# A change to a kernel

A Trainium2 kernel in Tile. Each change is traced through the code before it is run; then its result is given, and at the end why.

## The inputs

The reference program's inputs, by name, type and shape:

~~~text
x: float32 [8, 512, 256]
ctx_768: float32 [8, 512, 192]
g_xattn: float32 [1]
g_ffn: float32 [1]
L0_xattn_Wq: float32 [256, 256]
L0_xattn_bq: float32 [256]
L0_xattn_Wk: float32 [192, 256]
L0_xattn_bk: float32 [256]
L0_xattn_Wv: float32 [192, 256]
L0_xattn_bv: float32 [256]
L0_xattn_Wo: float32 [256, 256]
L0_xattn_bo: float32 [256]
L0_ffn_gate_weight: float32 [8, 256]
L0_ffn_w1: float32 [8, 1024, 256]
L0_ffn_b1: float32 [8, 1024]
L0_ffn_w2: float32 [8, 256, 1024]
L0_ffn_b2: float32 [8, 256]
~~~

## The kernel

This version passes the check below.

~~~python
from contextlib import ExitStack
import numpy as np
import concourse.bass as bass
import concourse.tile as tile
from concourse import mybir
from concourse._compat import with_exitstack
from concourse.masks import make_identity
F32 = mybir.dt.float32
F32R = mybir.dt.float32r
I32 = mybir.dt.int32
AF = mybir.ActivationFunctionType
ALU = mybir.AluOpType
AX = mybir.AxisListType
PSUM = bass.MemoryType.PSUM
DRAM = bass.MemoryType.DRAM
B, S, D, CK = 8, 512, 256, 192
NH, DH = 16, 16
E, H = 8, 1024
P = 128
NT = B * S
NTT = NT // P
KTH = 4 * 256 * 6
SCALE = DH ** -0.5
CLAMP = 10000.0
def f32(ap):
    return ap.bitcast(F32)
@with_exitstack
def gated_block(ctx, tc, x, ctxT, gx, gf, Wq, bq, Wk, bk, Wv, bv, Wo, bo, gwT, w1T, b1T, w2T, b2, out):
    nc = tc.nc
    pe, act, dve, pool, sp = nc.tensor, nc.scalar, nc.vector, nc.gpsimd, nc.sync
    cst = ctx.enter_context(tc.tile_pool(name="cst", bufs=1))
    drp = ctx.enter_context(tc.tile_pool(name="drp", bufs=1, space=DRAM))
    def ctile(shape, dt, name):
        return cst.tile(shape, dt, name=name, tag=name)
    ident = ctile([P, P], F32, "ident")
    make_identity(nc, ident)
    ones = ctile([P, P], F32, "ones")
    pool.memset(ones, 1.0)
    logits = ctile([P, NTT, E], F32, "logits")
    gates = ctile([P, NTT, E], F32, "gates")
    b1s = ctile([P, E, H // P], F32, "b1s")
    sp.dma_start(b1s, b1T)
    b2b = ctile([P, E, D], F32, "b2b")
    pool.dma_start(b2b, b2.rearrange("(o e) d -> o e d", o=1).broadcast_to([P, E, D]))
    tg = ctile([P, 2], F32, "tg")
    graw = ctile([P, 2], F32, "graw")
    sp.dma_start(graw[:, 0:1], gx.rearrange("(o e) -> o e", o=1).broadcast_to([P, 1]))
    sp.dma_start(graw[:, 1:2], gf.rearrange("(o e) -> o e", o=1).broadcast_to([P, 1]))
    act.activation(tg, graw, AF.Tanh)
    x1d = drp.tile([NT, D], F32, name="x1d")
    xhd = drp.tile([P, 2, NT], F32, name="xhd")
    xld = drp.tile([P, 2, NT], F32, name="xld")
    with ExitStack() as actx:
        wp = actx.enter_context(tc.tile_pool(name="wp", bufs=1))
        p1 = actx.enter_context(tc.tile_pool(name="p1", bufs=1))
        p2 = actx.enter_context(tc.tile_pool(name="p2", bufs=2))
        dr2 = actx.enter_context(tc.tile_pool(name="dr2", bufs=2, space=DRAM))
        ps_s = actx.enter_context(tc.tile_pool(name="ps_s", bufs=2, space=PSUM))
        ps_m = actx.enter_context(tc.tile_pool(name="ps_m", bufs=3, space=PSUM))
        ps_o = actx.enter_context(tc.tile_pool(name="ps_o", bufs=1, space=PSUM))
        def wtile(shape, dt, name):
            return wp.tile(shape, dt, name=name, tag=name)
        def split_w(raw, shape, name):
            hi, lo = wtile(shape, F32R, name + "h"), wtile(shape, F32R, name + "l")
            dve.tensor_copy(hi, raw)
            dve.tensor_tensor(lo, raw, f32(hi), ALU.subtract)
            return hi, lo
        def load_w(src, name):
            raw = p1.tile([P, 2, D], F32, name=name + "r", tag="wraw", bufs=2)
            act.dma_start(raw, src.rearrange("(c p) n -> p c n", p=P))
            return split_w(raw, [P, 2, D], name)
        def load_kv(src, name):
            raw = p1.tile([P, 2, D], F32, name=name + "r", tag="wraw", bufs=2)
            act.dma_start(raw[:, 0, :], src[0:P])
            act.dma_start(raw[0:64, 1, :], src[P:CK])
            act.dma_start(raw[64:P, 1, :], src[P:CK])
            hi, lo = split_w(raw, [P, 2, D], name)
            dve.memset(f32(lo)[64:P, 1, :], 0.0)
            return hi, lo
        NB = 2
        qs = [wtile([100, 8, S], F32R, f"qs{i}") for i in range(NB)]
        ks = [wtile([100, 4, S], F32R, f"ks{i}") for i in range(NB)]
        vs = [wtile([P, 4, NH, 32], F32, f"vs{i}") for i in range(2)]
        mxall = wtile([P, 2 * B, 32], F32, "mxall")
        def layernorm(src, name):
            st = p2.tile([P, 4, 6], F32, name="st" + name, tag="st")
            mv = p2.tile([P, 4, 2], F32, name="mv" + name, tag="mv")
            for t in range(4):
                dve.bn_stats(st[:, t, :], src[:, t, :])
            for t in range(4):
                dve.bn_aggr(mv[:, t, :], st[:, t, :])
            v = p2.tile([P, 4], F32, name="v" + name, tag="v")
            r = p2.tile([P, 4], F32, name="r" + name, tag="r")
            u = p2.tile([P, 4], F32, name="u" + name, tag="u")
            nm = p2.tile([P, 4], F32, name="nm" + name, tag="nm")
            dve.tensor_scalar(v, mv[:, :, 1], 1e-5, None, ALU.add)
            sh = p2.tile([P, 4], I32, name="sh" + name, tag="sh")
            dve.tensor_scalar(sh, v.bitcast(I32), 1, None, ALU.logical_shift_right)
            dve.tensor_scalar(r.bitcast(I32), sh, -1.0, 1597463007.0, ALU.mult, ALU.add)
            for _ in range(3):
                pool.tensor_tensor(u, r, r, ALU.mult)
                pool.tensor_tensor(u, u, v, ALU.mult)
                pool.tensor_scalar(u, u, -0.5, 1.5, ALU.mult, ALU.add)
                pool.tensor_tensor(r, r, u, ALU.mult)
            pool.tensor_tensor(nm, mv[:, :, 0], r, ALU.mult)
            pool.tensor_scalar(nm, nm, -1.0, None, ALU.mult)
            xn = p1.tile([P, 4, D], F32, name="xn" + name, tag="xn")
            for t in range(4):
                act.activation(xn[:, t, :], src[:, t, :], AF.Identity, bias=nm[:, t : t + 1], scale=r[:, t : t + 1])
            return xn
        def transposed(xn, name):
            hi = p1.tile([P, 2, S], F32R, name="h" + name, tag="xth")
            lo = p1.tile([P, 2, S], F32R, name="l" + name, tag="xtl")
            for c in range(2):
                pt = ps_m.tile([P, S], F32, name=f"pt{name}{c}", tag="m")
                for t in range(4):
                    pe.transpose(pt[:, t * P : (t + 1) * P], xn[:, t, c * P : (c + 1) * P], ident)
                act.copy(hi[:, c, :], pt)
                dve.tensor_tensor(lo[:, c, :], pt, f32(hi[:, c, :]), ALU.subtract)
            return hi, lo
        def load(b):
            xb = p2.tile([P, 4, D], F32, name=f"x{b}", tag="x", bufs=3)
            sp.dma_start(xb, x[b].rearrange("(t p) d -> p t d", p=P))
            c0 = p1.tile([P, S], F32, name=f"c0{b}", tag="c0")
            c1 = p1.tile([P, S], F32, name=f"c1{b}", tag="c1")
            sp.dma_start(c0, ctxT[b, 0:P])
            sp.dma_start(c1[0:64], ctxT[b, P:CK])
            sp.dma_start(c1[64:P], ctxT[b, P:CK])
            return xb, c0, c1
        def front(b, raw):
            xb, c0, c1 = raw
            c0h = p1.tile([P, S], F32R, name=f"c0h{b}", tag="c0h")
            c0l = p1.tile([P, S], F32R, name=f"c0l{b}", tag="c0l")
            c1x = p1.tile([P, S], F32R, name=f"c1x{b}", tag="c1x")
            pool.tensor_copy(c0h, c0)
            pool.tensor_tensor(c0l, c0, f32(c0h), ALU.subtract)
            pool.tensor_copy(c1x, c1)
            pool.tensor_tensor(c1x[64:P], c1[64:P], f32(c1x[64:P]), ALU.subtract)
            xn = layernorm(xb, f"a{b}")
            xth, xtl = transposed(xn, f"xt{b}")
            qd = dr2.tile([2, 4, 2, 3, 16, S], F32, name=f"qd{b}", tag="qd")
            kd = dr2.tile([2, 4, 2, 3, 16, S], F32, name=f"kd{b}", tag="kd")
            for m in range(2):
                ms = slice(m * P, (m + 1) * P)
                pq = ps_m.tile([P, S], F32, name=f"pq{b}{m}", tag="m")
                terms = [(w[:, c, ms], xt[:, c, :]) for c in range(2) for w, xt in ((wqh, xth), (wql, xth), (wqh, xtl))]
                for i, (w, xt) in enumerate(terms):
                    pe.matmul(pq, w, xt, start=i == 0, stop=i == len(terms) - 1)
                pk = ps_m.tile([P, S], F32, name=f"pk{b}{m}", tag="m")
                terms = [(wkh[:, 0, ms], c0h), (wkl[:, 0, ms], c0h), (wkh[:, 0, ms], c0l), (wkh[:, 1, ms], c1x), (wkl[:, 1, ms], c1x)]
                for i, (w, xt) in enumerate(terms):
                    pe.matmul(pk, w, xt, start=i == 0, stop=i == len(terms) - 1)
                for ps, bias, d, pieces, nm in ((pq, bqs, qd, (0, 1, 0), "q"), (pk, bks, kd, (0, 0, 1), "k")):
                    hl = p1.tile([P, 2, S], F32R, name=f"{nm}hl{b}{m}", tag=nm + "hl")
                    act.activation(hl[:, 0, :], ps, AF.Identity, bias=bias[:, m : m + 1])
                    dve.scalar_tensor_tensor(hl[:, 1, :], ps, bias[:, m : m + 1], f32(hl[:, 0, :]), ALU.add, ALU.subtract)
                    for r, piece in enumerate(pieces):
                        sp.dma_start(d[m, :, :, r].rearrange("i par d n -> (i par) d n"), f32(hl[:, piece, :]))
            vt = vs[b % 2]
            for t2 in range(2):
                pv = ps_m.tile([P, 2, D], F32, name=f"pv{b}{t2}", tag="m")
                for tt in range(2):
                    ts_ = slice((2 * t2 + tt) * P, (2 * t2 + tt + 1) * P)
                    terms = [(c0h[:, ts_], wvh[:, 0, :]), (c0h[:, ts_], wvl[:, 0, :]), (c0l[:, ts_], wvh[:, 0, :]), (c1x[:, ts_], wvh[:, 1, :]), (c1x[:, ts_], wvl[:, 1, :])]
                    for i, (l, r_) in enumerate(terms):
                        pe.matmul(pv[:, tt, :], l, r_, start=i == 0, stop=i == len(terms) - 1)
                for tt in range(2):
                    dve.tensor_tensor(
                        vt[:, 2 * t2 + tt, :, 0:16],
                        pv[:, tt, :].rearrange("p (h d) -> p h d", d=16),
                        bvb.rearrange("p (h d) -> p h d", d=16),
                        ALU.add,
                    )
            return qd, kd
        def maxima(b, c, qd, kd):
            n = (2 * b + c) % NB
            q, k = qs[n], ks[n]
            for par in range(2):
                sp.dma_start(
                    f32(q)[par * 48 : par * 48 + 48, par * 4 : par * 4 + 4, :],
                    qd[c, :, par].rearrange("i r d n -> (r d) i n"),
                )
            sp.dma_start(f32(k)[0:96], kd[c].rearrange("i par r d n -> (par r d) i n"))
            mx = mxall[:, n_half(b, c), :].rearrange("p (h t) -> p h t", t=4)
            for hd in range(8):
                for t in range(4):
                    pm = ps_m.tile([P, S], F32, name=f"pm{b}{c}{hd}{t}", tag="m")
                    pe.matmul(pm, q[0:96, hd, t * P : (t + 1) * P], k[0:96, hd % 4, :], start=True, stop=True)
                    dve.tensor_reduce(mx[:, hd, t : t + 1], pm, AX.X, ALU.max)
            pt = ps_m.tile([32, P], F32, name=f"pmt{b}{c}", tag="m")
            pe.transpose(pt, mx.rearrange("p h t -> p (h t)"), ident)
            mh = p2.tile([32, P], F32R, name=f"mh{b}{c}", tag="mh")
            ml = p2.tile([32, P], F32R, name=f"ml{b}{c}", tag="ml")
            act.mul(mh, pt, -1.0)
            dve.scalar_tensor_tensor(ml, pt, -1.0, f32(mh), ALU.mult, ALU.subtract)
            for par in range(2):
                for i, mm in enumerate((mh, ml)):
                    row = 96 + 2 * par + i
                    sp.dma_start(
                        f32(q)[row : row + 1, par * 4 : par * 4 + 4, :].rearrange("o h (t n) -> o (h t) n", n=P),
                        f32(mm)[par * 16 : par * 16 + 16],
                    )
        def n_half(b, c):
            return 2 * b + c
        def scores(b, c, od):
            n = (2 * b + c) % NB
            q, k = qs[n], ks[n]
            vt = vs[b % 2]
            for par in range(2):
                po = ps_o.tile([P, S], F32, name=f"po{b}{c}{par}", tag="o")
                for kt in range(4):
                    pr = p2.tile([P, 4, S], F32, name=f"pr{b}{c}{par}{kt}", tag="pr", bufs=3)
                    for i2 in range(2):
                        pss = ps_s.tile([P, 2, S], F32, name=f"pss{b}{c}{par}{kt}{i2}", tag="s")
                        for i in range(2):
                            pe.matmul(
                                pss[:, i, :],
                                k[0:100, 2 * i2 + i, kt * P : (kt + 1) * P],
                                q[0:100, par * 4 + 2 * i2 + i, :],
                                start=True,
                                stop=True,
                            )
                        act.activation(pr[:, 2 * i2 : 2 * i2 + 2, :], pss, AF.Exp, scale=SCALE)
                    for i in range(4):
                        pe.matmul(
                            po[32 * i : 32 * i + 32, :],
                            vt[:, kt, 8 * c + 2 * i + par, :],
                            pr[:, i, :],
                            start=kt == 0,
                            stop=kt == 3,
                        )
                osb = p2.tile([P, S], F32, name=f"osb{b}{c}{par}", tag="osb")
                act.copy(osb, po)
                sp.dma_start(od[c, :, par], osb)
        def tail(b, od, xb):
            sm = p2.tile([P, 64], F32, name=f"sm{b}", tag="sm")
            sp.dma_start(sm, od[:, :, :, 16, :].rearrange("c i par (s n) -> (c i par) s n", n=64))
            dve.reciprocal(sm, sm)
            rd = dr2.tile([2, 8, S], F32, name=f"rd{b}", tag="rd")
            sp.dma_start(rd.rearrange("c m (s n) -> (c m s) n", n=64), sm)
            oc = p1.tile([P, 2, S], F32, name=f"oc{b}", tag="oc")
            rc = p1.tile([P, 2, S], F32, name=f"rc{b}", tag="rc")
            for c in range(2):
                sp.dma_start(oc[:, c, :], od[c, :, :, 0:16, :].rearrange("i par d n -> (i par) d n"))
                sp.dma_start(rc[:, c, :], rd[c].rearrange("m (o n) -> m o n", o=1).broadcast_to([8, 16, S]))
            pool.tensor_tensor(oc, oc, rc, ALU.mult)
            oh = p1.tile([P, 2, S], F32R, name=f"oh{b}", tag="oh")
            ol = p1.tile([P, 2, S], F32R, name=f"ol{b}", tag="rc")
            act.copy(oh, oc)
            pool.tensor_tensor(ol, oc, f32(oh), ALU.subtract)
            for t in range(4):
                pool.tensor_tensor(xb[:, t, :], xb[:, t, :], tgbo, ALU.add)
            for t2 in range(2):
                pp = ps_m.tile([P, 2, D], F32, name=f"pp{b}{t2}", tag="m")
                for tt in range(2):
                    ts_ = slice((2 * t2 + tt) * P, (2 * t2 + tt + 1) * P)
                    terms = [(l[:, c, ts_], w[:, c, :]) for c in range(2) for l, w in ((oh, woh), (oh, wol), (ol, woh))]
                    for i, (l, w) in enumerate(terms):
                        pe.matmul(pp[:, tt, :], l, w, start=i == 0, stop=i == len(terms) - 1)
                dve.scalar_tensor_tensor(
                    xb[:, 2 * t2 : 2 * t2 + 2, :], pp, tg[:, 0:1], xb[:, 2 * t2 : 2 * t2 + 2, :], ALU.mult, ALU.add
                )
            sp.dma_start(x1d[b * S : (b + 1) * S].rearrange("(t p) d -> p t d", p=P), xb)
            xn2 = layernorm(xb, f"f{b}")
            x2h, x2l = transposed(xn2, f"x2{b}")
            sp.dma_start(xhd[:, :, b * S : (b + 1) * S], f32(x2h))
            sp.dma_start(xld[:, :, b * S : (b + 1) * S], f32(x2l))
            pg = ps_m.tile([P, 4, E], F32, name=f"pg{b}", tag="m")
            for t in range(4):
                ts_ = slice(t * P, (t + 1) * P)
                terms = [(l[:, c, ts_], w[:, c, :]) for c in range(2) for l, w in ((x2h, gwh), (x2h, gwl), (x2l, gwh))]
                for i, (l, w) in enumerate(terms):
                    pe.matmul(pg[:, t, :], l, w, start=i == 0, stop=i == len(terms) - 1)
            dve.tensor_copy(logits[:, 4 * b : 4 * b + 4, :], pg)
        raw = load(0)
        wqh, wql = load_w(Wq, "wq")
        wkh, wkl = load_kv(Wk, "wk")
        bqs, bks = wtile([P, 2], F32, "bqs"), wtile([P, 2], F32, "bks")
        act.dma_start(bqs, bq.rearrange("(c p) -> p c", p=P))
        act.dma_start(bks, bk.rearrange("(c p) -> p c", p=P))
        wvh, wvl = load_kv(Wv, "wv")
        woh, wol = load_w(Wo, "wo")
        graw_w = wtile([P, 2, E], F32, "gwr")
        act.dma_start(graw_w, gwT.rearrange("(c p) e -> p c e", p=P))
        gwh, gwl = split_w(graw_w, [P, 2, E], "gw")
        bvb, tgbo = wtile([P, D], F32, "bvb"), wtile([P, D], F32, "tgbo")
        pool.dma_start(bvb, bv.rearrange("(o d) -> o d", o=1).broadcast_to([P, D]))
        pool.dma_start(tgbo, bo.rearrange("(o d) -> o d", o=1).broadcast_to([P, D]))
        pool.tensor_scalar(tgbo, tgbo, tg[:, 0:1], None, ALU.mult)
        for t in qs:
            pool.memset(f32(t), 0.0)
        for t in ks:
            pool.memset(f32(t)[96:100], 1.0)
        for t in vs:
            pool.memset(t, 1.0)
        st = {}
        ods = {}
        st[0] = front(0, raw)
        raws = {0: raw}
        raws[1] = load(1)
        maxima(0, 0, *st[0])
        for h in range(2 * B):
            b, c = h // 2, h % 2
            if c == 0:
                ods[b] = dr2.tile([2, 4, 2, 32, S], F32, name=f"od{b}", tag="od")
                if b + 1 < B:
                    st[b + 1] = front(b + 1, raws[b + 1])
                    if b + 2 < B:
                        raws[b + 2] = load(b + 2)
            if h + 1 < 2 * B:
                maxima((h + 1) // 2, (h + 1) % 2, *st[(h + 1) // 2])
            scores(b, c, ods[b])
            if c == 1:
                tail(b, ods[b], raws[b][0])
    lflat = logits.rearrange("p t e -> p (t e)")
    with tc.tile_pool(name="th", bufs=1) as th, tc.tile_pool(name="thp", bufs=2, space=PSUM) as thp:
        cmp_ = th.tile([P, NTT * E], F32, name="cmp")
        cnt = th.tile([P, 1], F32, name="cnt")
        T = th.tile([P, 1], I32, name="T")
        xm = th.tile([P, 1], I32, name="xm")
        inc = th.tile([P, 1], I32, name="inc")
        f = th.tile([P, 1], I32, name="f")
        one = th.tile([P, 1], F32, name="one")
        def at_most(name):
            dve.tensor_scalar(cmp_, lflat, f.bitcast(F32), 0.0, ALU.is_lt, ALU.add, accum_out=cnt)
            pc = thp.tile([P, 1], F32, name=name, tag="pc")
            pe.matmul(pc, ones, cnt, start=True, stop=True)
            return pc
        dve.memset(f, 0)
        pc = at_most("pcs")
        dve.tensor_scalar(one, pc, KTH - 0.5, None, ALU.is_lt)
        dve.tensor_scalar(inc, one, 1.0, -1.0, ALU.mult, ALU.add)
        dve.tensor_scalar(xm, inc, -2147483648, None, ALU.bitwise_or)
        dve.tensor_scalar(T, inc, -1, -2147483648, ALU.bitwise_xor, ALU.bitwise_and)
        for bit in range(30, -1, -1):
            dve.scalar_tensor_tensor(f, T, 1 << bit, xm, ALU.bitwise_or, ALU.bitwise_xor)
            pc = at_most(f"pc{bit}")
            dve.tensor_scalar(inc, pc, KTH - 0.5, float(1 << bit), ALU.is_lt, ALU.mult)
            dve.tensor_tensor(T, T, inc, ALU.bitwise_or)
        dve.tensor_tensor(f, T, xm, ALU.bitwise_xor)
        gf_ = gates.rearrange("p t e -> p (t e)")
        dve.scalar_tensor_tensor(gf_, lflat, f.bitcast(F32), lflat, ALU.is_ge, ALU.mult)
        dve.tensor_scalar(gf_, gf_, tg[:, 1:2], None, ALU.mult)
    with ExitStack() as fctx:
        fp = fctx.enter_context(tc.tile_pool(name="fp", bufs=1))
        fw = fctx.enter_context(tc.tile_pool(name="fw", bufs=2))
        fh = fctx.enter_context(tc.tile_pool(name="fh", bufs=3))
        ps1 = fctx.enter_context(tc.tile_pool(name="ps1", bufs=3, space=PSUM))
        ps2 = fctx.enter_context(tc.tile_pool(name="ps2", bufs=1, space=PSUM))
        xh = fp.tile([P, 2, NT], F32R, name="xh")
        xl = fp.tile([P, 2, NT], F32R, name="xl")
        acc = fp.tile([P, NTT, D], F32, name="acc")
        for u in range(8):
            us = slice(u * S, (u + 1) * S)
            sp.dma_start(f32(xh)[:, :, us], xhd[:, :, us])
            sp.dma_start(f32(xl)[:, :, us], xld[:, :, us])
            act.dma_start(acc[:, 4 * u : 4 * u + 4, :], x1d[us].rearrange("(t p) d -> p t d", p=P))
        def load_expert(e):
            r1 = fw.tile([P, 2, H], F32, name=f"r1{e}", tag="r1", bufs=1)
            r2 = fw.tile([P, 8, D], F32, name=f"r2{e}", tag="r2", bufs=1)
            sp.dma_start(r1, w1T[e].rearrange("(c p) h -> p c h", p=P))
            sp.dma_start(r2, w2T[e].rearrange("(c p) d -> p c d", p=P))
            w1h = fw.tile([P, 2, H], F32R, name=f"w1h{e}", tag="w1h")
            w1l = fw.tile([P, 2, H], F32R, name=f"w1l{e}", tag="w1l")
            w2x = fw.tile([P, 8, 2, D], F32R, name=f"w2x{e}", tag="w2x")
            en = dve if e == 0 else pool
            for c in range(2):
                en.tensor_copy(w1h[:, c, :], r1[:, c, :])
                en.tensor_tensor(w1l[:, c, :], r1[:, c, :], f32(w1h[:, c, :]), ALU.subtract)
            for c in range(0, 8, 4):
                en.tensor_copy(w2x[:, c : c + 4, 0, :], r2[:, c : c + 4, :])
                en.tensor_tensor(w2x[:, c : c + 4, 1, :], r2[:, c : c + 4, :], f32(w2x[:, c : c + 4, 0, :]), ALU.subtract)
            return w1h, w1l, w2x
        for e in range(E):
            w1h, w1l, w2x = load_expert(e)
            for u in range(8):
                us = slice(u * S, (u + 1) * S)
                p2s = [ps2.tile([P, 2 * D], F32, name=f"y{e}{u}{tt}", tag=f"y{tt}") for tt in range(4)]
                for hc in range(8):
                    hs = slice(hc * P, (hc + 1) * P)
                    ph = ps1.tile([P, S], F32, name=f"ph{e}{u}{hc}", tag="ph")
                    terms = [(w[:, c, hs], xt[:, c, us]) for c in range(2) for w, xt in ((w1h, xh), (w1l, xh), (w1h, xl))]
                    for i, (w, xt) in enumerate(terms):
                        pe.matmul(ph, w, xt, start=i == 0, stop=i == len(terms) - 1)
                    hf = fh.tile([P, S], F32, name=f"hf{e}{u}{hc}", tag="hf")
                    hh = fh.tile([P, S], F32R, name=f"hh{e}{u}{hc}", tag="hh")
                    hl = fh.tile([P, S], F32R, name=f"hl{e}{u}{hc}", tag="hl")
                    act.activation(hf, ph, AF.Gelu_apprx_tanh, bias=b1s[:, e, hc : hc + 1])
                    act.copy(hh, hf)
                    dve.tensor_tensor(hl, hf, f32(hh), ALU.subtract)
                    for tt in range(4):
                        tts = slice(tt * P, (tt + 1) * P)
                        pe.matmul(p2s[tt], hh[:, tts], w2x[:, hc, :, :].rearrange("p a d -> p (a d)"), start=hc == 0, stop=False)
                        pe.matmul(p2s[tt][:, 0:D], hl[:, tts], w2x[:, hc, 0, :], start=False, stop=hc == 7)
                for tt in range(4):
                    t = 4 * u + tt
                    g = gates[:, t, e : e + 1]
                    for half in range(2):
                        dve.scalar_tensor_tensor(acc[:, t, :], p2s[tt][:, half * D : (half + 1) * D], g, acc[:, t, :], ALU.mult, ALU.add)
                    dve.scalar_tensor_tensor(acc[:, t, :], b2b[:, e, :], g, acc[:, t, :], ALU.mult, ALU.add)
                if e == E - 1:
                    sp.dma_start(out.rearrange("b (t p) d -> p (b t) d", p=P)[:, 4 * u : 4 * u + 4, :], acc[:, 4 * u : 4 * u + 4, :])
def kernel(**inputs):
    import concourse.bacc as bacc
    from concourse.bass_utils import run_bass_kernel_spmd
    a = {k: np.asarray(v) for k, v in inputs.items()}
    arrays = {
        "x": a["x"],
        "ctxT": a["ctx_768"].transpose(0, 2, 1),
        "gx": a["g_xattn"],
        "gf": a["g_ffn"],
        "Wq": a["L0_xattn_Wq"],
        "bq": a["L0_xattn_bq"],
        "Wk": a["L0_xattn_Wk"],
        "bk": a["L0_xattn_bk"],
        "Wv": a["L0_xattn_Wv"],
        "bv": a["L0_xattn_bv"],
        "Wo": a["L0_xattn_Wo"],
        "bo": a["L0_xattn_bo"],
        "gwT": a["L0_ffn_gate_weight"].T,
        "w1T": a["L0_ffn_w1"].transpose(0, 2, 1),
        "b1T": a["L0_ffn_b1"].reshape(E, H // P, P).transpose(2, 0, 1),
        "w2T": a["L0_ffn_w2"].transpose(0, 2, 1),
        "b2": a["L0_ffn_b2"],
    }
    arrays = {k: np.ascontiguousarray(v) for k, v in arrays.items()}
    nc = bacc.Bacc("TRN2", target_bir_lowering=False, num_devices=1)
    args = [nc.dram_tensor(n, v.shape, mybir.dt.from_np(v.dtype), kind="ExternalInput").ap() for n, v in arrays.items()]
    args.append(nc.dram_tensor("out", (B, S, D), F32, kind="ExternalOutput").ap())
    with tile.TileContext(nc) as tc:
        gated_block(tc, *args)
    r = run_bass_kernel_spmd(nc, [arrays], core_ids=[0])
    return r.results[0]["out"]
~~~

## The check

Each version is built for the chip and then run in the instruction-level simulator with its race detector on. The run must end, and the outputs must be finite and agree with the reference within bounds. A version can fail by a data race, a semaphore race, a deadlock, NaN or inf, wrong values, a read of memory that it has not written, or a refusal by the build. The simulator fills memory that was never written with NaN and refuses most reads of bytes that still belong to an earlier tile. Tile gives a tile its slot at its first write; tiles of one tag take their slots in the order in which the code first writes them, while other ready work may be reordered; a deadlock over slots is found when the kernel is built. The race detector takes semaphore waits and drains, with what follows from them, as order. Queue order serves between TensorE's matmuls and transposes, except in the row-tile case below; on another engine it does not order a compute instruction's write after an earlier compute instruction's read, whatever the distance. It also counts as data races, when nothing orders them, two engines on one PSUM bank and 32-partition quadrant, reads included; two matmuls from different row tiles of one tiling mode into one bank and quadrant; and two Pool instructions in which different Q7 cores both read or both write the same 16 partitions, the cores being counted from each operand's start partition. A wait on an engine's compute instruction covers its earlier compute instructions. Most reads of SBUF or PSUM bytes last written under another tensor's name are refused, padding included.

## Change 1, to the kernel above

~~~diff
--- before.py
+++ after.py
@@ -40,8 +40,6 @@
     gates = ctile([P, NTT, E], F32, "gates")
     b1s = ctile([P, E, H // P], F32, "b1s")
     sp.dma_start(b1s, b1T)
-    b2b = ctile([P, E, D], F32, "b2b")
-    pool.dma_start(b2b, b2.rearrange("(o e) d -> o e d", o=1).broadcast_to([P, E, D]))
     tg = ctile([P, 2], F32, "tg")
     graw = ctile([P, 2], F32, "graw")
     sp.dma_start(graw[:, 0:1], gx.rearrange("(o e) -> o e", o=1).broadcast_to([P, 1]))
@@ -56,7 +54,8 @@
         p2 = actx.enter_context(tc.tile_pool(name="p2", bufs=2))
         dr2 = actx.enter_context(tc.tile_pool(name="dr2", bufs=2, space=DRAM))
         ps_s = actx.enter_context(tc.tile_pool(name="ps_s", bufs=2, space=PSUM))
-        ps_m = actx.enter_context(tc.tile_pool(name="ps_m", bufs=3, space=PSUM))
+        ps_x = actx.enter_context(tc.tile_pool(name="ps_x", bufs=2, space=PSUM))
+        ps_m = actx.enter_context(tc.tile_pool(name="ps_m", bufs=1, space=PSUM))
         ps_o = actx.enter_context(tc.tile_pool(name="ps_o", bufs=1, space=PSUM))
         def wtile(shape, dt, name):
             return wp.tile(shape, dt, name=name, tag=name)
@@ -77,7 +76,7 @@
             hi, lo = split_w(raw, [P, 2, D], name)
             dve.memset(f32(lo)[64:P, 1, :], 0.0)
             return hi, lo
-        NB = 2
+        NB = 3
         qs = [wtile([100, 8, S], F32R, f"qs{i}") for i in range(NB)]
         ks = [wtile([100, 4, S], F32R, f"ks{i}") for i in range(NB)]
         vs = [wtile([P, 4, NH, 32], F32, f"vs{i}") for i in range(2)]
@@ -117,45 +116,55 @@
                     pe.transpose(pt[:, t * P : (t + 1) * P], xn[:, t, c * P : (c + 1) * P], ident)
                 act.copy(hi[:, c, :], pt)
                 dve.tensor_tensor(lo[:, c, :], pt, f32(hi[:, c, :]), ALU.subtract)
+                yield
             return hi, lo
+        FS, TS = 6, 1
+        def iter_load(b):
+            for _ in range(4):
+                yield
+            load(b)
+        xbs, qds, kds, ods, raws = {}, {}, {}, {}, {}
         def load(b):
-            xb = p2.tile([P, 4, D], F32, name=f"x{b}", tag="x", bufs=3)
+            xb = xbs[b] = p2.tile([P, 4, D], F32, name=f"x{b}", tag="x", bufs=4)
             sp.dma_start(xb, x[b].rearrange("(t p) d -> p t d", p=P))
             c0 = p1.tile([P, S], F32, name=f"c0{b}", tag="c0")
             c1 = p1.tile([P, S], F32, name=f"c1{b}", tag="c1")
             sp.dma_start(c0, ctxT[b, 0:P])
             sp.dma_start(c1[0:64], ctxT[b, P:CK])
             sp.dma_start(c1[64:P], ctxT[b, P:CK])
-            return xb, c0, c1
-        def front(b, raw):
-            xb, c0, c1 = raw
+            raws[b] = c0, c1
+        def front(b):
+            xb = xbs[b]
+            c0, c1 = raws[b]
             c0h = p1.tile([P, S], F32R, name=f"c0h{b}", tag="c0h")
             c0l = p1.tile([P, S], F32R, name=f"c0l{b}", tag="c0l")
             c1x = p1.tile([P, S], F32R, name=f"c1x{b}", tag="c1x")
+            xn = layernorm(xb, f"a{b}")
             pool.tensor_copy(c0h, c0)
             pool.tensor_tensor(c0l, c0, f32(c0h), ALU.subtract)
             pool.tensor_copy(c1x, c1)
             pool.tensor_tensor(c1x[64:P], c1[64:P], f32(c1x[64:P]), ALU.subtract)
-            xn = layernorm(xb, f"a{b}")
-            xth, xtl = transposed(xn, f"xt{b}")
-            qd = dr2.tile([2, 4, 2, 3, 16, S], F32, name=f"qd{b}", tag="qd")
-            kd = dr2.tile([2, 4, 2, 3, 16, S], F32, name=f"kd{b}", tag="kd")
+            yield
+            yield
+            xth, xtl = yield from transposed(xn, f"xt{b}")
+            qd = qds[b] = dr2.tile([2, 4, 2, 3, 16, S], F32, name=f"qd{b}", tag="qd")
+            kd = kds[b] = dr2.tile([2, 4, 2, 3, 16, S], F32, name=f"kd{b}", tag="kd")
             for m in range(2):
                 ms = slice(m * P, (m + 1) * P)
-                pq = ps_m.tile([P, S], F32, name=f"pq{b}{m}", tag="m")
-                terms = [(w[:, c, ms], xt[:, c, :]) for c in range(2) for w, xt in ((wqh, xth), (wql, xth), (wqh, xtl))]
-                for i, (w, xt) in enumerate(terms):
-                    pe.matmul(pq, w, xt, start=i == 0, stop=i == len(terms) - 1)
-                pk = ps_m.tile([P, S], F32, name=f"pk{b}{m}", tag="m")
-                terms = [(wkh[:, 0, ms], c0h), (wkl[:, 0, ms], c0h), (wkh[:, 0, ms], c0l), (wkh[:, 1, ms], c1x), (wkl[:, 1, ms], c1x)]
-                for i, (w, xt) in enumerate(terms):
-                    pe.matmul(pk, w, xt, start=i == 0, stop=i == len(terms) - 1)
-                for ps, bias, d, pieces, nm in ((pq, bqs, qd, (0, 1, 0), "q"), (pk, bks, kd, (0, 0, 1), "k")):
+                qt = [(w[:, c, ms], xt[:, c, :]) for c in range(2) for w, xt in ((wqh, xth), (wql, xth), (wqh, xtl))]
+                kt = [(wkh[:, 0, ms], c0h), (wkl[:, 0, ms], c0h), (wkh[:, 0, ms], c0l), (wkh[:, 1, ms], c1x), (wkl[:, 1, ms], c1x)]
+                for terms, bias, d, pieces, nm in ((kt, bks, kd, (0, 0, 1), "k"), (qt, bqs, qd, (0, 1, 0), "q")):
+                    ps = ps_m.tile([P, S], F32, name=f"p{nm}{b}{m}", tag="m")
+                    for i, (w, xt) in enumerate(terms):
+                        pe.matmul(ps, w, xt, start=i == 0, stop=i == len(terms) - 1)
                     hl = p1.tile([P, 2, S], F32R, name=f"{nm}hl{b}{m}", tag=nm + "hl")
                     act.activation(hl[:, 0, :], ps, AF.Identity, bias=bias[:, m : m + 1])
                     dve.scalar_tensor_tensor(hl[:, 1, :], ps, bias[:, m : m + 1], f32(hl[:, 0, :]), ALU.add, ALU.subtract)
                     for r, piece in enumerate(pieces):
                         sp.dma_start(d[m, :, :, r].rearrange("i par d n -> (i par) d n"), f32(hl[:, piece, :]))
+                    yield
+            for _ in range(FS):
+                yield
             vt = vs[b % 2]
             for t2 in range(2):
                 pv = ps_m.tile([P, 2, D], F32, name=f"pv{b}{t2}", tag="m")
@@ -171,68 +180,75 @@
                         bvb.rearrange("p (h d) -> p h d", d=16),
                         ALU.add,
                     )
-            return qd, kd
-        def maxima(b, c, qd, kd):
-            n = (2 * b + c) % NB
-            q, k = qs[n], ks[n]
+                yield
+        def stack(h):
+            b, c = h // 2, h % 2
+            q, k = qs[h % NB], ks[h % NB]
             for par in range(2):
                 sp.dma_start(
                     f32(q)[par * 48 : par * 48 + 48, par * 4 : par * 4 + 4, :],
-                    qd[c, :, par].rearrange("i r d n -> (r d) i n"),
+                    qds[b][c, :, par].rearrange("i r d n -> (r d) i n"),
                 )
-            sp.dma_start(f32(k)[0:96], kd[c].rearrange("i par r d n -> (par r d) i n"))
-            mx = mxall[:, n_half(b, c), :].rearrange("p (h t) -> p h t", t=4)
-            for hd in range(8):
-                for t in range(4):
-                    pm = ps_m.tile([P, S], F32, name=f"pm{b}{c}{hd}{t}", tag="m")
-                    pe.matmul(pm, q[0:96, hd, t * P : (t + 1) * P], k[0:96, hd % 4, :], start=True, stop=True)
-                    dve.tensor_reduce(mx[:, hd, t : t + 1], pm, AX.X, ALU.max)
-            pt = ps_m.tile([32, P], F32, name=f"pmt{b}{c}", tag="m")
-            pe.transpose(pt, mx.rearrange("p h t -> p (h t)"), ident)
-            mh = p2.tile([32, P], F32R, name=f"mh{b}{c}", tag="mh")
-            ml = p2.tile([32, P], F32R, name=f"ml{b}{c}", tag="ml")
-            act.mul(mh, pt, -1.0)
-            dve.scalar_tensor_tensor(ml, pt, -1.0, f32(mh), ALU.mult, ALU.subtract)
-            for par in range(2):
-                for i, mm in enumerate((mh, ml)):
-                    row = 96 + 2 * par + i
-                    sp.dma_start(
-                        f32(q)[row : row + 1, par * 4 : par * 4 + 4, :].rearrange("o h (t n) -> o (h t) n", n=P),
-                        f32(mm)[par * 16 : par * 16 + 16],
+            sp.dma_start(f32(k)[0:96], kds[b][c].rearrange("i par r d n -> (par r d) i n"))
+        def maxima(g):
+            h, hd = g // 8, g % 8
+            q, k = qs[h % NB], ks[h % NB]
+            mx = mxall[:, h, :]
+            for t in range(4):
+                pm = ps_x.tile([P, S], F32, name=f"pm{h}{hd}{t}", tag="x")
+                pe.matmul(pm, q[0:96, hd, t * P : (t + 1) * P], k[0:96, hd % 4, :], start=True, stop=True)
+                dve.tensor_reduce(mx[:, hd * 4 + t : hd * 4 + t + 1], pm, AX.X, ALU.max)
+            if hd == 7:
+                pt = ps_x.tile([32, P], F32, name=f"pmt{h}", tag="x")
+                pe.transpose(pt, mx, ident)
+                mh = p2.tile([32, P], F32R, name=f"mh{h}", tag="mh")
+                ml = p2.tile([32, P], F32R, name=f"ml{h}", tag="ml")
+                act.mul(mh, pt, -1.0)
+                dve.scalar_tensor_tensor(ml, pt, -1.0, f32(mh), ALU.mult, ALU.subtract)
+                for par in range(2):
+                    for i, mm in enumerate((mh, ml)):
+                        row = 96 + 2 * par + i
+                        sp.dma_start(
+                            f32(q)[row : row + 1, par * 4 : par * 4 + 4, :].rearrange("o h (t n) -> o (h t) n", n=P),
+                            f32(mm)[par * 16 : par * 16 + 16],
+                        )
+        prs, pos = {}, {}
+        def scores(g):
+            h, par, kt = g // 8, g // 4 % 2, g % 4
+            q, k = qs[h % NB], ks[h % NB]
+            pr = prs[g] = p2.tile([P, 4, S], F32, name=f"pr{g}", tag="pr", bufs=3)
+            for i2 in range(2):
+                pss = ps_s.tile([P, 2, S], F32, name=f"pss{g}_{i2}", tag="s")
+                for i in range(2):
+                    pe.matmul(
+                        pss[:, i, :],
+                        k[0:100, 2 * i2 + i, kt * P : (kt + 1) * P],
+                        q[0:100, par * 4 + 2 * i2 + i, :],
+                        start=True,
+                        stop=True,
                     )
-        def n_half(b, c):
-            return 2 * b + c
-        def scores(b, c, od):
-            n = (2 * b + c) % NB
-            q, k = qs[n], ks[n]
-            vt = vs[b % 2]
-            for par in range(2):
-                po = ps_o.tile([P, S], F32, name=f"po{b}{c}{par}", tag="o")
-                for kt in range(4):
-                    pr = p2.tile([P, 4, S], F32, name=f"pr{b}{c}{par}{kt}", tag="pr", bufs=3)
-                    for i2 in range(2):
-                        pss = ps_s.tile([P, 2, S], F32, name=f"pss{b}{c}{par}{kt}{i2}", tag="s")
-                        for i in range(2):
-                            pe.matmul(
-                                pss[:, i, :],
-                                k[0:100, 2 * i2 + i, kt * P : (kt + 1) * P],
-                                q[0:100, par * 4 + 2 * i2 + i, :],
-                                start=True,
-                                stop=True,
-                            )
-                        act.activation(pr[:, 2 * i2 : 2 * i2 + 2, :], pss, AF.Exp, scale=SCALE)
-                    for i in range(4):
-                        pe.matmul(
-                            po[32 * i : 32 * i + 32, :],
-                            vt[:, kt, 8 * c + 2 * i + par, :],
-                            pr[:, i, :],
-                            start=kt == 0,
-                            stop=kt == 3,
-                        )
-                osb = p2.tile([P, S], F32, name=f"osb{b}{c}{par}", tag="osb")
-                act.copy(osb, po)
-                sp.dma_start(od[c, :, par], osb)
-        def tail(b, od, xb):
+                act.activation(pr[:, 2 * i2 : 2 * i2 + 2, :], pss, AF.Exp, scale=SCALE)
+        def values(g):
+            h, par, kt = g // 8, g // 4 % 2, g % 4
+            b, c = h // 2, h % 2
+            if kt == 0:
+                pos[h] = ps_o.tile([P, S], F32, name=f"po{g}", tag="o")
+            for i in range(4):
+                pe.matmul(
+                    pos[h][32 * i : 32 * i + 32, :],
+                    vs[b % 2][:, kt, 8 * c + 2 * i + par, :],
+                    prs[g][:, i, :],
+                    start=kt == 0,
+                    stop=kt == 3,
+                )
+            if kt == 3:
+                osb = p2.tile([P, S], F32, name=f"osb{g}", tag="osb")
+                act.copy(osb, pos[h])
+                if b not in ods:
+                    ods[b] = dr2.tile([2, 4, 2, 32, S], F32, name=f"od{b}", tag="od")
+                act.dma_start(ods[b][c, :, par], osb)
+        def tail(b):
+            xb, od = xbs[b], ods[b]
             sm = p2.tile([P, 64], F32, name=f"sm{b}", tag="sm")
             sp.dma_start(sm, od[:, :, :, 16, :].rearrange("c i par (s n) -> (c i par) s n", n=64))
             dve.reciprocal(sm, sm)
@@ -242,14 +258,22 @@
             rc = p1.tile([P, 2, S], F32, name=f"rc{b}", tag="rc")
             for c in range(2):
                 sp.dma_start(oc[:, c, :], od[c, :, :, 0:16, :].rearrange("i par d n -> (i par) d n"))
+            for c in range(2):
                 sp.dma_start(rc[:, c, :], rd[c].rearrange("m (o n) -> m o n", o=1).broadcast_to([8, 16, S]))
-            pool.tensor_tensor(oc, oc, rc, ALU.mult)
+            yield
+            yield
+            yield
+            for t in range(4):
+                pool.tensor_tensor(xb[:, t, :], xb[:, t, :], tgbo, ALU.add)
             oh = p1.tile([P, 2, S], F32R, name=f"oh{b}", tag="oh")
+            for c in range(2):
+                pool.tensor_tensor(oc[:, c, :], oc[:, c, :], rc[:, c, :], ALU.mult)
+                act.copy(oh[:, c, :], oc[:, c, :])
             ol = p1.tile([P, 2, S], F32R, name=f"ol{b}", tag="rc")
-            act.copy(oh, oc)
-            pool.tensor_tensor(ol, oc, f32(oh), ALU.subtract)
-            for t in range(4):
-                pool.tensor_tensor(xb[:, t, :], xb[:, t, :], tgbo, ALU.add)
+            for c in range(2):
+                pool.tensor_tensor(ol[:, c, :], oc[:, c, :], f32(oh[:, c, :]), ALU.subtract)
+            yield
+            yield
             for t2 in range(2):
                 pp = ps_m.tile([P, 2, D], F32, name=f"pp{b}{t2}", tag="m")
                 for tt in range(2):
@@ -260,11 +284,16 @@
                 dve.scalar_tensor_tensor(
                     xb[:, 2 * t2 : 2 * t2 + 2, :], pp, tg[:, 0:1], xb[:, 2 * t2 : 2 * t2 + 2, :], ALU.mult, ALU.add
                 )
+                yield
             sp.dma_start(x1d[b * S : (b + 1) * S].rearrange("(t p) d -> p t d", p=P), xb)
             xn2 = layernorm(xb, f"f{b}")
-            x2h, x2l = transposed(xn2, f"x2{b}")
+            yield
+            yield
+            yield
+            x2h, x2l = yield from transposed(xn2, f"x2{b}")
             sp.dma_start(xhd[:, :, b * S : (b + 1) * S], f32(x2h))
             sp.dma_start(xld[:, :, b * S : (b + 1) * S], f32(x2l))
+            yield
             pg = ps_m.tile([P, 4, E], F32, name=f"pg{b}", tag="m")
             for t in range(4):
                 ts_ = slice(t * P, (t + 1) * P)
@@ -272,46 +301,63 @@
                 for i, (l, w) in enumerate(terms):
                     pe.matmul(pg[:, t, :], l, w, start=i == 0, stop=i == len(terms) - 1)
             dve.tensor_copy(logits[:, 4 * b : 4 * b + 4, :], pg)
-        raw = load(0)
+            yield
+        dve.memset(f32(qs[0]), 0.0)
+        dve.memset(f32(ks[0])[96:100], 1.0)
+        load(0)
+        wkh, wkl = load_kv(Wk, "wk")
         wqh, wql = load_w(Wq, "wq")
-        wkh, wkl = load_kv(Wk, "wk")
         bqs, bks = wtile([P, 2], F32, "bqs"), wtile([P, 2], F32, "bks")
         act.dma_start(bqs, bq.rearrange("(c p) -> p c", p=P))
         act.dma_start(bks, bk.rearrange("(c p) -> p c", p=P))
+        bvb, tgbo = wtile([P, D], F32, "bvb"), wtile([P, D], F32, "tgbo")
+        gwh = gwl = None
         wvh, wvl = load_kv(Wv, "wv")
+        f0 = front(0)
+        for _ in range(8):
+            next(f0)
+        pool.dma_start(bvb, bv.rearrange("(o d) -> o d", o=1).broadcast_to([P, D]))
+        pool.dma_start(tgbo, bo.rearrange("(o d) -> o d", o=1).broadcast_to([P, D]))
+        for t in vs:
+            pool.memset(t, 1.0)
+        for n in range(1, NB):
+            pool.memset(f32(qs[n]), 0.0)
+            pool.memset(f32(ks[n])[96:100], 1.0)
+        stack(0)
+        for _ in f0:
+            pass
         woh, wol = load_w(Wo, "wo")
         graw_w = wtile([P, 2, E], F32, "gwr")
         act.dma_start(graw_w, gwT.rearrange("(c p) e -> p c e", p=P))
         gwh, gwl = split_w(graw_w, [P, 2, E], "gw")
-        bvb, tgbo = wtile([P, D], F32, "bvb"), wtile([P, D], F32, "tgbo")
-        pool.dma_start(bvb, bv.rearrange("(o d) -> o d", o=1).broadcast_to([P, D]))
-        pool.dma_start(tgbo, bo.rearrange("(o d) -> o d", o=1).broadcast_to([P, D]))
         pool.tensor_scalar(tgbo, tgbo, tg[:, 0:1], None, ALU.mult)
-        for t in qs:
-            pool.memset(f32(t), 0.0)
-        for t in ks:
-            pool.memset(f32(t)[96:100], 1.0)
-        for t in vs:
-            pool.memset(t, 1.0)
-        st = {}
-        ods = {}
-        st[0] = front(0, raw)
-        raws = {0: raw}
-        raws[1] = load(1)
-        maxima(0, 0, *st[0])
-        for h in range(2 * B):
-            b, c = h // 2, h % 2
-            if c == 0:
-                ods[b] = dr2.tile([2, 4, 2, 32, S], F32, name=f"od{b}", tag="od")
+        load(1)
+        stack(1)
+        LEAD = 11
+        NR = 16 * B
+        fronts = {16 * b - 24 - FS: b for b in range(1, B)}
+        tails = {16 * b + 16 + TS: b for b in range(B)}
+        running = []
+        for g in range(-LEAD - FS, NR + 40):
+            if g in fronts:
+                b = fronts[g]
+                running.append(front(b))
                 if b + 1 < B:
-                    st[b + 1] = front(b + 1, raws[b + 1])
-                    if b + 2 < B:
-                        raws[b + 2] = load(b + 2)
-            if h + 1 < 2 * B:
-                maxima((h + 1) // 2, (h + 1) % 2, *st[(h + 1) // 2])
-            scores(b, c, ods[b])
-            if c == 1:
-                tail(b, ods[b], raws[b][0])
+                    running.append(iter_load(b + 1))
+            if g in tails:
+                running.append(tail(tails[g]))
+            if 0 <= g + LEAD < NR:
+                maxima(g + LEAD)
+            if 0 <= g < NR:
+                scores(g)
+            if 1 <= g < NR + 1:
+                values(g - 1)
+                if g % 8 == 0 and g // 8 + 2 < 2 * B:
+                    stack(g // 8 + 2)
+            for it in list(running):
+                if next(it, 1) == 1:
+                    running.remove(it)
+        assert not running
     lflat = logits.rearrange("p t e -> p (t e)")
     with tc.tile_pool(name="th", bufs=1) as th, tc.tile_pool(name="thp", bufs=2, space=PSUM) as thp:
         cmp_ = th.tile([P, NTT * E], F32, name="cmp")
@@ -347,6 +393,8 @@
         fh = fctx.enter_context(tc.tile_pool(name="fh", bufs=3))
         ps1 = fctx.enter_context(tc.tile_pool(name="ps1", bufs=3, space=PSUM))
         ps2 = fctx.enter_context(tc.tile_pool(name="ps2", bufs=1, space=PSUM))
+        b2b = fp.tile([P, E, D], F32, name="b2b")
+        pool.dma_start(b2b, b2.rearrange("(o e) d -> o e d", o=1).broadcast_to([P, E, D]))
         xh = fp.tile([P, 2, NT], F32R, name="xh")
         xl = fp.tile([P, 2, NT], F32R, name="xl")
         acc = fp.tile([P, NTT, D], F32, name="acc")
@@ -427,7 +475,7 @@
     nc = bacc.Bacc("TRN2", target_bir_lowering=False, num_devices=1)
     args = [nc.dram_tensor(n, v.shape, mybir.dt.from_np(v.dtype), kind="ExternalInput").ap() for n, v in arrays.items()]
     args.append(nc.dram_tensor("out", (B, S, D), F32, kind="ExternalOutput").ap())
-    with tile.TileContext(nc) as tc:
+    with tile.TileContext(nc, schedule_with_timeline_sim=True) as tc:
         gated_block(tc, *args)
     r = run_bass_kernel_spmd(nc, [arrays], core_ids=[0])
     return r.results[0]["out"]
~~~

### Trace

1. The diff, in order.
 - `b2b` leaves `cst` (8192 bytes per partition) and returns later in `fp`.
 - PSUM: `ps_m` goes from 3 to 1 buffer, and a new `ps_x` has 2.
 - `NB` goes from 2 to 3, so there is one more `qs` and one more `ks`.
 - `transposed`, `front` and `tail` become generators. `iter_load` is new, and tag "x" has 4 buffers.
 - In `front`, k now comes before q, each through one "m" tile.
 - `maxima` is cut into `stack(h)` and 128 steps of `maxima(g)`.
 - `scores` is split into `scores(g)` and `values(g)`. The store of `osb` moves to the act queue, and `ods[b]` is made lazily.
 - `tail` multiplies and splits per `c`.
 - The set-up is reordered, and `gwh` is bound late.
 - The main loop is a new loop over `g` from -17 to 167.
 - TileContext gains a flag. What it does inside the builder is not printed.

2. PSUM banks. Each `ps_s` tile [P,2,S] is 4 KiB, so two buffers take 4 banks. `ps_x` takes 2, `ps_m` 1 and `ps_o` 1. The sum is 8, which the Trainium skill's PSUM page gives as the banks per partition. It fits exactly.

3. SBUF in the attention phase, in bytes per partition.
 - cst: 512+512+1024+1024+256+32+32 = 3392.
 - wp: qs 3×16384 = 49152, ks 3×8192 = 24576, vs 16384, mxall 2048, four weight pairs 16384, gw 192, bvb and tgbo 2048, bqs and bks 64. Sum 110848.
 - p1: wraw 4096, xn 4096, xth and xtl 8192, c0 and c1 4096, c0h/c0l/c1x 6144, qhl and khl 8192, oc/rc/oh 12288. Sum 47104.
 - p2: x 16384, pr 24576, osb 4096, mh and ml 2048, sm 512, small ones 576. Sum 48192.
 - The total is 209536. The Trainium skill's SBUF page gives about 208 KiB usable. The margin is about 3,300, so it fits.
 - The FFN phase keeps its total, because `b2b` only changes pool: fp 106496, fw 81920, fh 18432, cst 3392, sum 210240. It is under the limit.

4. Generators: does any name get read before it is bound? `front(0)` is advanced 8 times.
 - Calls 1 and 2 do the layernorm and its waits, calls 3 and 4 the two transposes, and calls 5 to 8 k and q for both `m`. `qds[0]` and `kds[0]` are set in call 5, so `stack(0)` finds them.
 - `bvb` is filled by `pool.dma_start(bvb, ...)` before `for _ in f0` reaches the pv lines.
 - `gwh` is first read in `tail`, after it is rebound.
 - `next(it, 1) == 1` removes only finished generators, since a yield gives None. The last tail starts at 16·7+17 = 129 and ends well before 167.

5. Can tag "x" deadlock?
 - `load(b+1)` is in trip 16b-26, the fifth call of `iter_load`. Its slot was x(b-3)'s.
 - `tail(b-3)` starts at 16b-31, and its eighth call, with `layernorm(xb, ...)`, falls in trip 16b-24. So the load is written two trips before the old tile's last read.
 - Does that tail need the load? It uses `od(b-3)`, sm, rd, oc, rc, oh, xn and "m" tiles. The "m" tiles written before them belong to `front(b)`, which reads x(b), not x(b+1). Other ready work may pass a write that lacks a slot, so there is no cycle.

6. The `vs` reuse. `front(b)` reaches pv0 in call 15, trip 16b-16. The last read of `vs[b % 2]` for b-2 is `values(16b-17)`, also in trip 16b-16, and `values` precedes the generators in the trip. First use for b is `values(16b)` in trip 16b+1. The order of program text is the right one, and Tile tracks these accesses.

7. The `od` path. `values(16b+15)` is in trip 16b+16 and writes the fourth part of `ods[b]`; `tail(b)` reads it from 16b+17. The DMA store on act and the load on sp touch one DRAM tile, for which Tile makes the wait.

8. Who fills each q/k pair? Slot is `h % NB`. `stack(0)` and `stack(1)` are called in the set-up. In the loop:
 `if 1 <= g < NR + 1:` holds `values(g - 1)` and, nested in it, `if g % 8 == 0 and g // 8 + 2 < 2 * B:` with `stack(g // 8 + 2)`.
 - g=0 would give `stack(2)`, but 1 <= 0 is false, so the nested line is not reached.
 - g=8 gives `stack(3)`, g=16 `stack(4)`, and g=104 `stack(15)`.
 - Negative g also fail the outer test.
 Is `stack(2)` called anywhere else? The set-up has only `stack(0)` and `stack(1)`, and no other call is printed. So `stack(2)` is never called.

9. What does half 2 read? It uses `qs[2]` and `ks[2]`. The writes to them before are `pool.memset(f32(qs[n]), 0.0)` and `pool.memset(f32(ks[n])[96:100], 1.0)`. Rows 0 to 95 of `ks[2]` have no writer until `stack(5)` at g=24.
 - `maxima(16)` is in trip g=5, with h=2, and does `pe.matmul(pm, q[0:96, hd, ...], k[0:96, hd % 4, :], ...)`. It reads `ks[2][0:96]`, 96 partitions never written.
 - Could an earlier tile's bytes be there? `ks2` has its own tag in a bufs=1 pool opened after `cst`, and no pool was closed before, so the bytes are fresh and hold the NaN fill. Zero in q does not hide it, since 0·NaN is NaN.

10. Does another order of issue avoid it? No. `stack(5)` comes after `maxima(16)` in the code and writes half 5's data, held behind the earlier reads. `scores(16)` at g=16 would read the same rows.

11. Remaining new accesses: `pool.tensor_tensor` on oc and rc has SBUF operands only. `dve.memset` of `qs[0]` covers the 100 rows that pool used to clear. The reads of `pm` by dve from `ps_x` tiles each have their own bank. Nothing here fails sooner.

12. Forecast: the fault of step 9 is certain on every schedule. The matmuls of half 2 take rows of `ks[2]` that nothing has written, and the NaN in the maxima is its consequence. The read of unwritten memory is expected first.

Verdict before the run: it reads memory that it has not written, or goes out of bounds (chance of passing: 4 in 100).

### Result

The version read memory that it had not written, or went out of bounds.

~~~text
RuntimeError: Attempt to read data for sbuf tensor ks2_107 (id: 18) accessed memory that's uninitialized
~~~

## Trying a fix

Steps 8 and 9 already found this fault: the tensor `ks2_107` (id 18) in the message is `ks[2]`, which half 2 reads without `stack(2)`. The repair must let the loop reach `stack` at g=0 while negative g stay excluded.

~~~diff
--- before.py
+++ after.py
@@ -353,6 +353,6 @@
             if 1 <= g < NR + 1:
                 values(g - 1)
-                if g % 8 == 0 and g // 8 + 2 < 2 * B:
-                    stack(g // 8 + 2)
+            if g >= 0 and g % 8 == 0 and g // 8 + 2 < 2 * B:
+                stack(g // 8 + 2)
             for it in list(running):
                 if next(it, 1) == 1:
~~~

At g=0 `stack(2)` fills `qs[2]` and `ks[2]`, five trips before `maxima(16)`; `front(1)` has written the c=0 pieces in trips -10 and -9. Halves 3 to 15 keep their trips, and no tile is added. The remaining risk is a fault that the early stop hid, chiefly a race in the new order. A pass is likely. Chance of passing: 85 in 100.

The patched version passed the check.

The pass confirms that the call at g=0 was the missing one and that no further fault stops the simulated run; the patched version was not run on a chip. The patch cures the fault: half 2 gets its own q and k, while the other halves keep their trips and the change keeps its pipeline. The risk named before the run did not come true: no race was reported.

## Why change 1 failed

The deciding rule, that bytes must be written before they are read, is the check's, shown by the message. In the first kernel `maxima(b, c, qd, kd)` made the fills itself for every half, so no loop condition could skip a fill without skipping the maxima that read it.

By the code a chip would be harmed too: batch 1's c=0 heads would use zeros in rows 0 to 95 of q, and in those of k whatever bytes lay there.

The trace in hindsight. Step 8 decided it, by running the nested condition at g=0; step 9 then found the first reader, and the message names the same buffer. Recounted: 209536 and 210240 bytes, the trips of steps 5 to 7, and `stack(5)` at g=24 all agree with the code. The pass of the patched version agrees with steps 2, 3 and 5, that space and slots suffice. Step 1 left the effect of `schedule_with_timeline_sim=True` open, and the verdict did not rest on it.

To carry over. When a fill is split from its use and issued ahead in a software-pipelined loop, list every index that the prologue and loop conditions produce, first trip included, and check that every index a later step reads is among them. A guard meant for another call can skip one when it encloses the fill.
